# First version of a hand-synchronised heat-diffusion layer with residual and row layernorm: split-precision matmuls, a 16-slot adjacency ring, and rolled loops on five engines

A Trainium2 kernel in raw Bass, reviewed for correctness before it was run.

## The reference

~~~python
import numpy as np
import jax
import jax.numpy as jnp
def _softmax(x, axis=-1):
    return jax.nn.softmax(x, axis=axis)
def _gelu(x):
    return jax.nn.gelu(x, approximate=True)
def _silu(x):
    return jax.nn.silu(x)
def _sigmoid(x):
    return jax.nn.sigmoid(x)
def _layernorm(x, axis=-1, eps=1e-05):
    m = jnp.mean(x, axis=axis, keepdims=True)
    v = jnp.var(x, axis=axis, keepdims=True)
    return (x - m) / jnp.sqrt(v + eps)
def _scatter_add(tgt, idx, src, axis=0):
    return tgt.at[idx].add(src)
def _segment_sum(src, seg, n):
    return jax.ops.segment_sum(src, seg, n)
kernel_name = 'mk_adj_resnorm_d1_adj_r2_a5696c'
def setup_inputs(seed: int=0):
    np.random.seed(seed)
    _w = jnp.asarray
    def _rec_inputs():
        import jax
        import jax.numpy as jnp
        _gk = jax.random.key(seed)
        x = -0.0005207 + 1.001 * jax.random.normal(jax.random.fold_in(_gk, 1), (4096, 128), jnp.float32)
        _a = jax.random.bernoulli(jax.random.fold_in(_gk, 2), 0.000488281, (4096, 4096))
        _a = jnp.logical_or(_a, jnp.swapaxes(_a, -1, -2))
        _a = jnp.logical_or(_a, jnp.eye(4096, dtype=bool))
        _af = _a.astype(jnp.float32)
        _af = _af * jax.random.uniform(jax.random.fold_in(_gk, 3), (4096, 4096), jnp.float32, 0.05, 5.41998)
        adj = _af
        return (x, adj)
    x, adj = _rec_inputs()
    def _L0_gnn_setup():
        import jax, jax.numpy as jnp
        import numpy as np
        N = 4096
        C = 128
        key = jax.random.key(seed)
        k1, k2, k3 = jax.random.split(key, 3)
        x = jax.random.normal(k1, (N, C), dtype=jnp.float32)
        evals = jax.random.uniform(k2, (N,), dtype=jnp.float32)
        evecs = jax.random.normal(k3, (N, N), dtype=jnp.float32)
        t = jnp.ones((1,), dtype=jnp.float32)
        return {'x': x, 'evals': evals, 'evecs': evecs, 't': t}
    _L0_gnn_all = _L0_gnn_setup()
    _L0_gnn_in = {k: v for k, v in _L0_gnn_all.items() if k in ('evals', 't')}
    del _L0_gnn_all
    return {'x': x, 'adj': adj, 'L0_gnn_evals': _L0_gnn_in['evals'], 'L0_gnn_t': _L0_gnn_in['t']}
def reference(x, adj, L0_gnn_evals, L0_gnn_t):
    import jax
    import jax.numpy as jnp
    def _L0_gnn_ref(x, evals, evecs, t):
        import jax, jax.numpy as jnp
        import numpy as np
        N = 4096
        C = 128
        t_eff = jnp.clip(t[0], 1e-08, None)
        x_spec = jnp.einsum('nk,nc->kc', evecs, x)
        coefs = jnp.exp(-evals * t_eff)[:, None]
        out = jnp.einsum('nk,kc->nc', evecs, coefs * x_spec)
        return out
    x = _layernorm(x + _L0_gnn_ref(x, L0_gnn_evals, adj, L0_gnn_t), axis=-1)
    return x
_drawn_inputs = setup_inputs
def setup_inputs(seed=0):
    import zlib
    import numpy as np
    out = dict(_drawn_inputs(seed))
    spreads = {}
    factors = {}
    for name, (base, spread) in spreads.items():
        noise = np.random.default_rng([zlib.crc32(name.encode()), seed]).standard_normal(out[name].shape)
        drawn = base * np.exp(spread * noise) if base else spread * noise
        out[name] = jnp.asarray(drawn.astype(out[name].dtype))
    for name, factor in factors.items():
        out[name] = (out[name] * factor).astype(out[name].dtype)
    return out
~~~

## The kernel

A first version; none has passed the check yet.

The kernel computes layernorm(x + adj · (exp(-evals·t) · (adjᵀ · x))) while reading each 512×512 piece of `adj` from DRAM once. Each piece feeds the first product on arrival, stays in a 16-slot ring, and is transposed on TensorE nine groups later for the second product. Every fp32 operand is split into a float32r high part and a float32r remainder, and three products are summed, so accuracy stays close to fp32 at float32r speed. The steady state is a 16-step loop run three times on each compute engine, with semaphore targets offset by `turn`; the layernorm of finished row groups is interleaved with the last steps.

~~~python
from contextlib import ExitStack
import concourse.bass as bass
from concourse import mybir
F32 = mybir.dt.float32
F32R = mybir.dt.float32r
ALU = mybir.AluOpType
ACT = mybir.ActivationFunctionType
P = 128
W = 512
U = W // P
SLOTS = 16
EPS = 1e-5
T_MIN = 1e-8
def heat_layernorm(nc: bass.Bass, x: bass.AP, adj: bass.AP, evals: bass.AP, t: bass.AP, out: bass.AP):
    N, C = x.shape
    G = N // W
    B = N // W
    GROUPS = B * G
    LAG = G + 1
    KT = N // P
    TURNS = (GROUPS - LAG) // SLOTS
    LOOPED = TURNS * SLOTS
    assert C == P and N % W == 0 and SLOTS == 2 * G and B % 2 == 0
    x_rows = x.rearrange("(g p u) c -> g p u c", p=P, u=U)
    out_rows = out.rearrange("(g p u) c -> g p u c", p=P, u=U)
    adj_rows = adj.rearrange("(g p u) k -> g p u k", p=P, u=U)
    with ExitStack() as ctx:
        def sb(name, shape, dt=F32):
            return ctx.enter_context(nc.sbuf_tensor(name, shape, dt))
        def sem(name):
            return ctx.enter_context(nc.semaphore(name))
        adj_sb = sb("adj_sb", [P, SLOTS, U, W])
        x_hi = sb("x_hi", [P, G, U, C], F32R)
        x_lo = sb("x_lo", [P, G, U, C], F32R)
        acc = sb("acc", [P, G, W])
        a_hi = sb("a_hi", [P, 2, W], F32R)
        a_lo = sb("a_lo", [P, 2, W], F32R)
        at_hi = sb("at_hi", [P, 2, W], F32R)
        at_lo = sb("at_lo", [P, 2, W], F32R)
        y_sb = sb("y_sb", [P, W])
        s_hi = sb("s_hi", [P, 2, U, C], F32R)
        s_lo = sb("s_lo", [P, 2, U, C], F32R)
        ident = sb("ident", [P, P])
        evals_sb = sb("evals_sb", [KT, P])
        t_sb = sb("t_sb", [KT, 1])
        neg_t = sb("neg_t", [KT, 1])
        coef_rows = sb("coef_rows", [KT, P])
        coef = sb("coef", [P, KT])
        eps_sb = sb("eps_sb", [P, 1])
        stats = sb("stats", [P, U, 6])
        mean_var = sb("mean_var", [P, 2, U, 2])
        std = sb("std", [P, 2, U])
        rstd = sb("rstd", [P, 2, U])
        shift = sb("shift", [P, 2, U])
        y_ps = ctx.enter_context(nc.psum_tensor("y_ps", [P, 2, W], F32))
        o_ps = ctx.enter_context(nc.psum_tensor("o_ps", [P, 2, W], F32))
        at_ps = ctx.enter_context(nc.psum_tensor("at_ps", [P, U, W], F32))
        x_loaded = [sem(f"x_loaded{g}") for g in range(G)]
        adj_loaded = [sem(f"adj_loaded{k}") for k in range(SLOTS)]
        spectrum_loaded = sem("spectrum_loaded")
        out_stored = sem("out_stored")
        ident_zeroed = sem("ident_zeroed")
        ident_ready = sem("ident_ready")
        t_clipped = sem("t_clipped")
        t_ready = sem("t_ready")
        eps_ready = sem("eps_ready")
        coef_rows_ready = sem("coef_rows_ready")
        coef_transposed = sem("coef_transposed")
        coef_ready = sem("coef_ready")
        x_hi_ready = sem("x_hi_ready")
        x_lo_ready = sem("x_lo_ready")
        x_transposed = sem("x_transposed")
        a_hi_ready = sem("a_hi_ready")
        a_lo_ready_dve = sem("a_lo_ready_dve")
        a_lo_ready_pool = sem("a_lo_ready_pool")
        first_done = sem("first_done")
        at_transposed = sem("at_transposed")
        at_hi_ready = sem("at_hi_ready")
        at_lo_ready = sem("at_lo_ready")
        second_done = sem("second_done")
        acc_written = sem("acc_written")
        y_copied = sem("y_copied")
        y_transposed = sem("y_transposed")
        s_scaled = sem("s_scaled")
        s_hi_ready = sem("s_hi_ready")
        s_ready = sem("s_ready")
        rows_transposed = sem("rows_transposed")
        stats_ready = sem("stats_ready")
        mean_var_ready = sem("mean_var_ready")
        std_ready = sem("std_ready")
        rstd_ready = sem("rstd_ready")
        shift_ready = sem("shift_ready")
        rows_ready = sem("rows_ready")
        PROLOGUE = LAG * U
        def finished(i):
            return i - LAG - 1 - (GROUPS - G)
        def starts_block(i):
            return i % G == 0 and G <= i <= GROUPS
        block = ctx.enter_context(nc.Block())
        @block.sync
        def _(sp):
            def load(slot, g, b):
                return sp.dma_start(adj_sb[:, slot], adj_rows[g, :, :, bass.ts(b, W)]).then_inc(adj_loaded[slot], 16)
            for i in range(SLOTS):
                if i < G:
                    sp.dma_start(acc[:, i].rearrange("p (u c) -> p u c", u=U), x_rows[i]).then_inc(x_loaded[i], 16)
                load(i, i % G, i // G)
            with sp.Fori(0, GROUPS // SLOTS - 1) as turn:
                for v in range(SLOTS):
                    sp.wait_ge(at_transposed, turn * (SLOTS * U) + (v + 1) * U)
                    load(v, v % G, turn * 2 + (2 + v // G))
            for g in range(G):
                sp.wait_ge(rows_ready, U * (g + 1))
                sp.dma_start(out_rows[g], adj_sb[:, g, 0].rearrange("p (u c) -> p u c", u=U)).then_inc(out_stored, 16)
            sp.wait_ge(out_stored, 16 * G)
        @block.gpsimd
        def _(pool):
            pool.memset(ident[:], 0.0).then_inc(ident_zeroed, 1)
            pool.wait_ge(ident_zeroed, 1)
            pool.affine_select(out=ident[:], in_=ident[:], compare_op=ALU.not_equal, fill=1.0, base=0,
                               pattern=[[-1, P]], channel_multiplier=1).then_inc(ident_ready, 1)
            def split_low(n, at):
                pool.wait_ge(a_hi_ready, at + 1)
                pool.tensor_tensor(a_lo[:, n % 2], adj_sb[:, n // U % SLOTS, n % U], a_hi[:, n % 2].bitcast(F32),
                                   ALU.subtract).then_inc(a_lo_ready_pool, 1)
            with pool.Fori(0, TURNS) as turn:
                for n in range(PROLOGUE, PROLOGUE + SLOTS * U):
                    split_low(n, turn * (SLOTS * U) + n)
            for n in range(PROLOGUE + LOOPED * U, GROUPS * U):
                split_low(n, n)
        @block.scalar
        def _(act):
            act.dma_start(evals_sb[:], evals.rearrange("(k p) -> k p", p=P)).then_inc(spectrum_loaded, 16)
            act.dma_start(t_sb[:], t.rearrange("(a b) -> a b", a=1).to_broadcast([KT, 1])).then_inc(spectrum_loaded, 16)
            act.wait_ge(spectrum_loaded, 32)
            act.wait_ge(t_ready, 1)
            act.activation(coef_rows[:], evals_sb[:], ACT.Exp, scale=neg_t[:]).then_inc(coef_rows_ready, 1)
            def split_high(n, turn=0):
                i = n // U
                if n % U == 0:
                    act.wait_ge(adj_loaded[i % SLOTS], turn * 16 + 16 * (i // SLOTS + 1))
                if n >= 2:
                    act.wait_ge(first_done, turn * (SLOTS * U) + (n - 1))
                act.activation(a_hi[:, n % 2], adj_sb[:, i % SLOTS, n % U], ACT.Copy).then_inc(a_hi_ready, 1)
            def split_high_transposed(m, turn=0):
                act.wait_ge(at_transposed, turn * (SLOTS * U) + (m + 1))
                if m >= 2:
                    act.wait_ge(second_done, turn * (SLOTS * U) + (m - 1))
                act.activation(at_hi[:, m % 2], at_ps[:, m % U], ACT.Copy).then_inc(at_hi_ready, 1)
            def copy_y(b, turn=0):
                act.wait_ge(first_done, turn * (SLOTS * U) + G * U * (b + 1))
                if b >= 1:
                    act.wait_ge(s_ready, turn * 2 + b)
                act.activation(y_sb[:], y_ps[:, b % 2], ACT.Copy).then_inc(y_copied, 1)
            def split_s_high(b, turn=0):
                act.wait_ge(s_scaled, turn * 2 + (b + 1))
                if b >= 2:
                    act.wait_ge(second_done, turn * (SLOTS * U) + G * U * (b - 1))
                act.activation(s_hi[:, b % 2], y_sb[:].rearrange("p (u c) -> p u c", u=U), ACT.Copy).then_inc(s_hi_ready, 1)
            def step(i, turn=0):
                j = i - LAG
                for u in range(U):
                    if i < GROUPS:
                        split_high(i * U + u, turn)
                    if starts_block(i) and u == 1:
                        copy_y(i // G - 1, turn)
                    if j >= 0:
                        split_high_transposed(j * U + u, turn)
                    if starts_block(i) and u == 3:
                        split_s_high(i // G - 1, turn)
                    if u == 1 and finished(i) >= 1:
                        normalise(finished(i) - 1)
                    if u == 3 and finished(i) >= 0:
                        deviation(finished(i))
            def deviation(g):
                act.wait_ge(mean_var_ready, g + 1)
                if g >= 2:
                    act.wait_ge(rstd_ready, g - 1)
                act.activation(std[:, g % 2], mean_var[:, g % 2, :, 1], ACT.Sqrt, bias=eps_sb[:]).then_inc(std_ready, 1)
            def normalise(g):
                act.wait_ge(shift_ready, g + 1)
                for u in range(U):
                    act.activation(adj_sb[:, g, 0, u * C:(u + 1) * C], y_ps[:, g % 2, u * C:(u + 1) * C], ACT.Identity,
                                   scale=rstd[:, g % 2, u:u + 1], bias=shift[:, g % 2, u:u + 1]).then_inc(rows_ready, 1)
            for g in range(G):
                act.wait_ge(x_loaded[g], 16)
                act.activation(x_hi[:, g], acc[:, g].rearrange("p (u c) -> p u c", u=U), ACT.Copy).then_inc(x_hi_ready, 1)
                step(g)
            step(G)
            with act.Fori(0, TURNS) as turn:
                for i in range(LAG, LAG + SLOTS):
                    step(i, turn)
            act.wait_ge(eps_ready, 1)
            for i in range(LAG + LOOPED, GROUPS + LAG):
                step(i)
            normalise(G - 2)
            deviation(G - 1)
            normalise(G - 1)
        @block.vector
        def _(dve):
            dve.memset(eps_sb[:], EPS).then_inc(eps_ready, 1)
            dve.wait_ge(spectrum_loaded, 32)
            dve.tensor_scalar(neg_t[:], t_sb[:], T_MIN, -1.0, ALU.max, ALU.mult).then_inc(t_ready, 1)
            def split_low_transposed(m, turn=0):
                dve.wait_ge(at_hi_ready, turn * (SLOTS * U) + (m + 1))
                dve.tensor_tensor(at_lo[:, m % 2], at_ps[:, m % U], at_hi[:, m % 2].bitcast(F32),
                                  ALU.subtract).then_inc(at_lo_ready, 1)
            def accumulate(j, turn=0):
                dve.wait_ge(second_done, turn * (SLOTS * U) + U * (j + 1))
                dve.tensor_tensor(acc[:, j % G], o_ps[:, j % 2], acc[:, j % G], ALU.add).then_inc(acc_written, 1)
            def scale_s(b, turn=0):
                dve.wait_ge(y_transposed, turn * 2 + (b + 1))
                c = coef[:, bass.ds(turn * (2 * U) + b * U, U)].unsqueeze(2).to_broadcast([P, U, C])
                dve.tensor_tensor(y_sb[:].rearrange("p (u c) -> p u c", u=U),
                                  y_ps[:, b % 2].rearrange("p (u c) -> p u c", u=U), c, ALU.mult).then_inc(s_scaled, 1)
            def split_s_low(b, turn=0):
                dve.wait_ge(s_hi_ready, turn * 2 + (b + 1))
                dve.tensor_tensor(s_lo[:, b % 2], y_sb[:].rearrange("p (u c) -> p u c", u=U),
                                  s_hi[:, b % 2].bitcast(F32), ALU.subtract).then_inc(s_ready, 1)
            def step(i, turn=0):
                j = i - LAG
                for u in range(U):
                    m = j * U + u
                    if j >= 0 and m + 1 < GROUPS * U:
                        split_low_transposed(m + 1, turn)
                    if starts_block(i) and u == 2:
                        scale_s(i // G - 1, turn)
                    if starts_block(i) and u == 3:
                        split_s_low(i // G - 1, turn)
                    if u == 2 and finished(i) >= 0:
                        statistics(finished(i))
                    if u == 3 and finished(i) >= 0:
                        shift_and_scale(finished(i))
                if j >= 0:
                    accumulate(j, turn)
            def statistics(g):
                dve.wait_ge(rows_transposed, g + 1)
                for u in range(U):
                    dve.bn_stats(stats[:, u], y_ps[:, g % 2, u * C:(u + 1) * C]).then_inc(stats_ready, 1)
                dve.wait_ge(stats_ready, U * (g + 1))
                if g >= 2:
                    dve.wait_ge(std_ready, g - 1)
                for u in range(U):
                    last = dve.bn_aggr(mean_var[:, g % 2, u], stats[:, u])
                last.then_inc(mean_var_ready, 1)
            def shift_and_scale(g):
                dve.wait_ge(std_ready, g + 1)
                if g >= 2:
                    dve.wait_ge(rows_ready, U * (g - 1))
                dve.reciprocal(rstd[:, g % 2], std[:, g % 2]).then_inc(rstd_ready, 1)
                dve.wait_ge(rstd_ready, g + 1)
                dve.scalar_tensor_tensor(shift[:, g % 2], mean_var[:, g % 2, :, 0], -1.0, rstd[:, g % 2],
                                         ALU.mult, ALU.mult).then_inc(shift_ready, 1)
            for g in range(G):
                dve.wait_ge(x_hi_ready, g + 1)
                dve.tensor_tensor(x_lo[:, g], acc[:, g].rearrange("p (u c) -> p u c", u=U),
                                  x_hi[:, g].bitcast(F32), ALU.subtract).then_inc(x_lo_ready, 1)
                for n in range(g * U, (g + 1) * U):
                    dve.wait_ge(a_hi_ready, n + 1)
                    dve.tensor_tensor(a_lo[:, n % 2], adj_sb[:, g, n % U], a_hi[:, n % 2].bitcast(F32),
                                      ALU.subtract).then_inc(a_lo_ready_dve, 1)
                dve.wait_ge(x_transposed, g + 1)
                dve.wait_ge(x_lo_ready, g + 1)
                dve.tensor_copy(acc[:, g], at_ps[:, g % U]).then_inc(acc_written, 1)
                if g == 0:
                    dve.wait_ge(coef_transposed, 1)
                    dve.tensor_copy(coef[:], o_ps[:, 0, 0:KT]).then_inc(coef_ready, 1)
            for n in range(G * U, PROLOGUE):
                dve.wait_ge(a_hi_ready, n + 1)
                dve.tensor_tensor(a_lo[:, n % 2], adj_sb[:, n // U, n % U], a_hi[:, n % 2].bitcast(F32),
                                  ALU.subtract).then_inc(a_lo_ready_dve, 1)
            dve.wait_ge(coef_ready, 1)
            step(G)
            split_low_transposed(0)
            with dve.Fori(0, TURNS) as turn:
                for i in range(LAG, LAG + SLOTS):
                    step(i, turn)
            for i in range(LAG + LOOPED, GROUPS + LAG):
                step(i)
            statistics(G - 1)
            shift_and_scale(G - 1)
        @block.tensor
        def _(pe):
            pe.wait_ge(ident_ready, 1)
            def transpose_tiles(m):
                for u in range(U):
                    last = pe.transpose(at_ps[:, m % U, u * P:(u + 1) * P],
                                        adj_sb[:, m // U % SLOTS, u, m % U * P:(m % U + 1) * P], ident[:])
                last.then_inc(at_transposed, 1)
            def first_product(n, turn=0):
                i, y = n // U, y_ps[:, n // U // G % 2]
                g, u = i % G, n % U
                first, end = g == 0 and u == 0, g == G - 1 and u == U - 1
                pe.wait_ge(a_hi_ready, turn * (SLOTS * U) + (n + 1))
                if first and i // G >= 2:
                    pe.wait_ge(s_scaled, turn * 2 + (i // G - 1))
                pe.matmul(y, x_hi[:, g, u], a_hi[:, n % 2], start=first, stop=False)
                pe.matmul(y, x_lo[:, g, u], a_hi[:, n % 2], start=False, stop=False)
                if n < PROLOGUE:
                    pe.wait_ge(a_lo_ready_dve, n + 1)
                else:
                    pe.wait_ge(a_lo_ready_pool, turn * (SLOTS * U) + (n + 1 - PROLOGUE))
                pe.matmul(y, x_hi[:, g, u], a_lo[:, n % 2], start=False, stop=end).then_inc(first_done, 1)
            def second_product(m, turn=0):
                j, k, o = m // U, m % U, o_ps[:, m // U % 2]
                s = j // G % 2
                if k == 0:
                    if j % G == 0:
                        pe.wait_ge(s_ready, turn * 2 + (j // G + 1))
                    pe.wait_ge(acc_written, turn * SLOTS + (G + j - 1))
                pe.wait_ge(at_hi_ready, turn * (SLOTS * U) + (m + 1))
                pe.matmul(o, s_hi[:, s, k], at_hi[:, m % 2], start=k == 0, stop=False)
                pe.matmul(o, s_lo[:, s, k], at_hi[:, m % 2], start=False, stop=False)
                pe.wait_ge(at_lo_ready, turn * (SLOTS * U) + (m + 1))
                pe.matmul(o, s_hi[:, s, k], at_lo[:, m % 2], start=False, stop=k == U - 1).then_inc(second_done, 1)
            def transpose_y(b, turn=0):
                pe.wait_ge(y_copied, turn * 2 + (b + 1))
                for u in range(U):
                    last = pe.transpose(y_ps[:, b % 2, u * C:(u + 1) * C], y_sb[:, u * P:(u + 1) * P], ident[:])
                last.then_inc(y_transposed, 1)
            def step(i, turn=0):
                j = i - LAG
                for u in range(U):
                    m = j * U + u
                    if j >= 0 and m + 1 < GROUPS * U:
                        transpose_tiles(m + 1)
                    if i < GROUPS:
                        first_product(i * U + u, turn)
                    if starts_block(i) and u == 1:
                        transpose_y(i // G - 1, turn)
                    if j >= 0:
                        second_product(m, turn)
                    if u == 1 and finished(i) >= 0:
                        transpose_rows(finished(i))
            def transpose_rows(g):
                pe.wait_ge(acc_written, G + GROUPS - G + g + 1)
                if g >= 2:
                    pe.wait_ge(rows_ready, U * (g - 1))
                for u in range(U):
                    last = pe.transpose(y_ps[:, g % 2, u * C:(u + 1) * C], acc[:, g, u * P:(u + 1) * P], ident[:])
                last.then_inc(rows_transposed, 1)
            for g in range(G):
                pe.wait_ge(x_loaded[g], 16)
                if g >= U:
                    pe.wait_ge(acc_written, g - U + 1)
                for u in range(U):
                    last = pe.transpose(at_ps[:, g % U, u * P:(u + 1) * P], acc[:, g, u * C:(u + 1) * C], ident[:])
                last.then_inc(x_transposed, 1)
                if g == 0:
                    pe.wait_ge(coef_rows_ready, 1)
                    pe.transpose(o_ps[:, 0, 0:KT], coef_rows[:], ident[0:KT, 0:KT]).then_inc(coef_transposed, 1)
                pe.wait_ge(x_lo_ready, g + 1)
                step(g)
            step(G)
            pe.wait_ge(acc_written, U + 1)
            transpose_tiles(0)
            with pe.Fori(0, TURNS) as turn:
                for i in range(LAG, LAG + SLOTS):
                    step(i, turn)
            for i in range(LAG + LOOPED, GROUPS + LAG):
                step(i)
            transpose_rows(G - 1)
def kernel(x, adj, L0_gnn_evals, L0_gnn_t):
    import numpy as np
    from concourse import bacc
    from concourse.bass_utils import run_bass_kernel_spmd
    nc = bacc.Bacc("TRN2", target_bir_lowering=False, num_devices=1)
    given = {"x": x, "adj": adj, "evals": L0_gnn_evals, "t": L0_gnn_t}
    arrays = {name: np.ascontiguousarray(a) for name, a in given.items()}
    ins = [nc.dram_tensor(name, a.shape, mybir.dt.from_np(a.dtype), kind="ExternalInput").ap()
           for name, a in arrays.items()]
    out = nc.dram_tensor("out", arrays["x"].shape, F32, kind="ExternalOutput").ap()
    heat_layernorm(nc, *ins, out)
    return run_bass_kernel_spmd(nc, [arrays], core_ids=[0]).results[0]["out"]
~~~

## The check

The check is the build for the chip, then a run in the instruction-level simulator with its race detector on. The run must end, and the outputs must be finite and agree with the reference within bounds. The ways it can end:

A. it passes
B. a data race: two accesses to the same memory (SBUF, PSUM or DRAM) that nothing orders, a PSUM bank conflict among them
C. a semaphore race: a wait that different increments can meet, or an increment or clear that is not ordered with a wait and can change what the wait sees
D. deadlock or hang: instructions wait on each other for ever, whether the build finds the cycle, the simulator stops, or the run times out
E. NaN or inf turns up in an output or on the way
F. wrong values: finite, but they differ from the reference by more than the check allows
G. a read of memory that was never written or still holds another tile's data, or an access out of bounds
H. the build refuses the kernel: no space, an operand or instruction that the hardware rules do not allow, or a check of the builder such as low-precision accumulation
I. the chip stops the program with an error

## The review, before the run

Constants: G=8, B=8, GROUPS=64, LAG=9, TURNS=3, LOOPED=48. The loop covers steps 9–56 and the tail 57–72.

**Guards inside the rolled loops (least trusted).** Python tests such as `if m >= 2` see the first trip's index on every trip.
- In `split_high_transposed`, m=0 and m=1 skip the `second_done` wait on turns 1 and 2, when the true tiles are 64, 65, 128 and 129. Tile 64 overwrites `at_hi[0]`, last read by second_product(62). ACT still waits `at_transposed` ≥ 65, and PE issues `transpose_tiles(64)` after second_product(62). The Trainium skill's TensorE page says matmuls finish in program order, so the skipped wait is redundant. Tile 65 follows second_product(63) in the same way.
- `split_s_high` with b=1 skips its wait on later turns (true b=3, needing `second_done` ≥ 64). At that step ACT has already waited `second_done` ≥ 94 for tile 95.
- The other guards (`n >= 2`, `b >= 1`, `i // G >= 2`, `n < PROLOGUE`) take the right branch for every looped index.

**Adjacency ring.** SP reloads slot v after `at_transposed` ≥ 64·turn + 4(v+1). PE reaches that count only after first_product of the same group, which waited for the high and low splits, so the ACT, Pool and DVE reads are finished. The reload is issued about seven steps before use. In the loop, `adj_loaded` targets are 16 or 32 plus 16·turn, matching each slot's loads.

**PSUM.** `y_ps`, `o_ps` and `at_ps` use 2+2+4 full banks.
- `at_ps`: tile m+1 reuses the bank of tile m−3. second_product(m−1) already waited `at_lo_ready` ≥ m. DVE reads tile m only after `at_hi_ready`, so ACT has left that bank.
- `at_ps` handover from the x transposes: tile 0 waits `acc_written` ≥ 5. Banks 1 and 3 have no exact wait, but PE has waited `a_lo_ready_dve` ≥ 36, which DVE raises after all eight copies.
- `o_ps`: second_product(j) waits `acc_written` ≥ G+j−1, so accumulate(j−2) has read the bank. This also orders DVE's read-modify-write of `acc`. The coefficient read of bank 0 is ordered through `coef_ready` and `s_ready`.
- `y_ps`: block b+2 waits `s_scaled` ≥ b+1. `transpose_y` waits `y_copied`. The open accumulation is always in the other bank.

**Split buffers.** `a_hi`/`a_lo` reuse follows `first_done` ≥ n−1. `s_hi` and `s_lo` follow `second_done` and `s_hi_ready`. `y_sb` is refilled only after `s_ready` ≥ b.

**Layernorm tail.** finished(66)=0 and finished(72)=6; group 7 follows the loops. `transpose_rows` waits `acc_written` ≥ 65+g, which is 8 + (56+g) + 1. `stats`, `mean_var`, `std`, `rstd` and `shift` reuse is closed by `std_ready`, `rstd_ready` and `rows_ready`. Same-engine reads wait on `stats_ready` and `rstd_ready`. Slots 0–7, reused for output, last held groups 48–55, already transposed. Final totals are `rows_ready` 32, `acc_written` 72 and 256 tiles.

**Deadlock.** At a block step the wait of DVE's scale at u=2 is met by PE and ACT work from u=1. The `split_low_transposed` call before `split_s_low` needs ACT's next step, which waits on earlier PE products and transposes, the adjacency load and the scale. The tail chain also has no cycle.

**Layout, reads and numerics.** Rows `(g p u)` are consistent among `x`, `adj`, `acc` and the output. Column tile k pairs with `s_hi[:, s, k]` and coef column 4b+k. No unwritten byte is read. The split drops only low×low; the Trainium skill's DMA page says a float32r destination casts, which supports `hi` being rounded on write. `bn_aggr` should supply the population variance that the reference uses.

**Build.** SBUF is about 208,780 bytes per partition against the roughly 208 KiB (212,992 bytes) usable on the Trainium skill's SBUF page, so it fits narrowly. PSUM is exactly full. Remaining doubts are Pool writing float32r, waits on register expressions, and the dynamic `coef` slice, whose maximum end is 28 of 32.

Chances: A 0.68, B 0.08, C 0.02, D 0.04, E 0.01, F 0.05, G 0.02, H 0.09, I 0.01.

Forecast: A

## The result

The version passed the check.

## Why

The version passed: the build accepted it, the run ended, the race detector raised nothing and the values agreed. The reasons below come from the code. No run leaves a part out, so each slip named is not run.

**Frozen indices in the rolled loops.** Guards and on-chip buffer indices, except the `coef` slice, are fixed when the code is built, so each must hold on all three trips. One trip covers 16 groups: two column blocks, 64 tiles and one ring lap. So `y_ps[:, b % 2]`, `o_ps[:, j % 2]`, `at_ps[:, m % U]`, `a_hi[:, n % 2]` and the slot index name the same place on every trip. The assertion `SLOTS == 2 * G and B % 2 == 0` protects this. With one block per trip, the true block's parity would alternate from trip to trip while `b % 2` stayed fixed. (Not run.)

**Waits skipped on later trips.** In `split_high_transposed`, loop tiles 0 and 1 carry no `second_done` wait, and on the second trip they are true tiles 64 and 65.
- Tile 64 overwrites `at_hi[0]`, last used by product 62. Its remaining wait needs `at_transposed` at 65.
- PE's step runs `transpose_tiles(m + 1)`, then the first product, then `second_product(m)`. Transpose 64 therefore follows product 62, and in-order completion on PE covers the missing wait. Tile 65 follows product 63 in the same way.
- Transposing two tiles ahead would let transpose 64 come before product 62 and remove this cover. (Not run.)

`split_s_high` for loop block 1 skips its wait too. On the second trip it is block 3, which needs `second_done` at 64. In the same step ACT has already waited for 94 before tile 95.

**Ring reuse.** SP waits `turn * (SLOTS * U) + (v + 1) * U` before it refills slot v. That count includes all four tiles of the group leaving the slot. With `v * U`, the refill could overwrite a group whose four tiles were still unread. (Not run.)

**Accumulator and `o_ps`.** The wait `turn * SLOTS + (G + j - 1)` counts the eight x copies plus the accumulations through j−2, the last reader of that bank. With one less, accumulate(j−2) would no longer be counted, and its read would be ordered through the previous product's `at_lo_ready` wait, since DVE runs accumulate(j−2) before that split. (Not run.)

**Block turn without a cycle.** In code order, for b from 1 on, DVE at step 8(b+1), u=3, runs `split_low_transposed(32b)` and then `split_s_low(b)`; for b=0 the two come in the other order. PE's `second_product(32b)`, one step later, waits for that `s_ready`. The DVE split needs ACT's high part of tile 32b. ACT must first finish its own step 8(b+1), whose `split_s_high(b)` waits for the scale that DVE ran at u=2. It then needs a first product and a transpose from PE's earlier step, the second product of tile 32b−2 and the adjacency load. None of these lies behind PE's wait.

**Tail without a cycle.** `transpose_rows(g)`, for g up to 6 at step 66+g, waits for `acc_written` at 65+g: eight x copies and 57+g accumulations. The last of these is accumulate(56+g), at the end of DVE's step 65+g. It waits for the last second product of PE's step 65+g. Before it DVE needs tile 4(57+g), which PE transposed in step 65+g and ACT handles at u=0 of step 66+g, and, from g=1, `rows_transposed` and `std_ready` for group g−1, which PE and ACT raise in step 65+g. From g=2 `transpose_rows(g)` also waits for normalise(g−2), which ACT runs in step 65+g.

**Build and values.** The tensors come to 208,780 bytes per partition, and PSUM is exactly full. The pass settles that Pool may write float32r here and that the register-based waits and `coef` slice build. It also shows that the three-product split is accurate enough.

The evidence does not show the error margin, nor which single waits are redundant.

## On a chip

A simulator pass leaves open how silicon rounds on a float32r write and in a float32r product, and whether the in-order completion that covers the skipped `second_done` waits of the transposed tiles holds there as simulated. It also says nothing of run time. The dependence on rounding and order rests on the code; no chip run is shown.

## The review in hindsight

The forecast was right. The deciding step was to list the Python guards inside the rolled loops and work out the true index on later trips. Tiles 64 and 65 and block 3 really do lose a wait, and the review found what replaces it: PE's program order for the tiles, and the earlier wait for 94 for the block. Stopping at the missing wait would have pointed to a data race.

The handover of `at_ps` from the x transposes was also checked closely. The review saw that banks 1 and 3 have no exact `acc_written` wait, and found the cover in `a_lo_ready_dve` at 36.

One part was thin. "The tail chain also has no cycle" is stated without a trace, although PE, ACT and DVE wait on one another there. The trace exists and closes: the PE and ACT work that accumulate(56+g) depends on does not wait for `transpose_rows(g)`, and normalise(g−2) lies in ACT's previous step. The 0.09 for a build refusal was a fair reserve for float32r on Pool and the register expressions, which the printed code alone could not close.

## What to carry to other kernels

When a Python-unrolled body is placed in a hardware loop, list every Python `if` and every modulo index in it and evaluate each with the true index of later trips. A frozen modulo index matches the unrolled code on every trip if one trip advances it by a whole number of periods; otherwise check every reuse of its buffers again across the trip boundary. Where a guard drops a wait on later trips, name the other wait, with its count, or the engine's completion order that covers it, and check that the engine does complete in that order. For each wait inside a step, find the code that meets it and check that this code does not lie behind the waiter.
